# A change to a kernel

A Trainium2 kernel in raw Bass. Each change is traced through the code before it is run; then its result is given, and at the end why.

## The inputs

From the reference program:

~~~python
kernel_name = 'mk_adj_preln_d2_adj_r2_2010b6'
_drawn_inputs = setup_inputs
def setup_inputs(seed: int=0):
    np.random.seed(seed)
    _w = jnp.asarray
    def _rec_inputs():
        import jax
        import jax.numpy as jnp
        _gk = jax.random.key(seed)
        x = -0.000929 + 1 * jax.random.normal(jax.random.fold_in(_gk, 1), (8192, 64), jnp.float32)
        _a = jax.random.bernoulli(jax.random.fold_in(_gk, 2), 0.000244141, (8192, 8192))
        _a = jnp.logical_or(_a, jnp.swapaxes(_a, -1, -2))
        _a = jnp.logical_or(_a, jnp.eye(8192, dtype=bool))
        _af = _a.astype(jnp.float32)
        _af = _af * jax.random.uniform(jax.random.fold_in(_gk, 3), (8192, 8192), jnp.float32, 0.05, 1)
        adj = _af
        return (x, adj)
    x, adj = _rec_inputs()
    def _L0_gnn_setup():
        import jax, jax.numpy as jnp
        import numpy as np
        P_DROP = 0.1
        key = jax.random.key(seed)
        k1, k2, k3 = jax.random.split(key, 3)
        N, D = (8192, 64)
        x = jax.random.normal(k1, (N, D), dtype=jnp.float32)
        adj = jax.random.uniform(k2, (N, N), dtype=jnp.float32)
        u = jax.random.uniform(k3, (N, D), dtype=jnp.float32)
        return {'x': x, 'adj': adj, 'u': u}
    _L0_gnn_all = _L0_gnn_setup()
    _L0_gnn_in = {k: v for k, v in _L0_gnn_all.items() if k in ('u',)}
    del _L0_gnn_all
    def _L1_gnn_setup():
        import jax, jax.numpy as jnp
        import numpy as np
        N = 8192
        F_IN = 64
        F_OUT = 64
        key = jax.random.key(seed)
        k1, k2, k3 = jax.random.split(key, 3)
        inp = jax.random.normal(k1, (N, F_IN), dtype=jnp.float32)
        adj = jax.random.uniform(k2, (N, N), dtype=jnp.float32)
        limit = np.sqrt(6.0 / (F_IN + F_OUT)).astype(np.float32)
        W = jax.random.uniform(k3, (F_IN, F_OUT), dtype=jnp.float32, minval=-limit, maxval=limit)
        b = jnp.zeros((F_OUT,), dtype=jnp.float32)
        return {'input': inp, 'adj': adj, 'W': W, 'b': b}
    _L1_gnn_all = _L1_gnn_setup()
    _L1_gnn_in = {k: v for k, v in _L1_gnn_all.items() if k in ('W', 'b')}
    del _L1_gnn_all
    return {'x': x, 'adj': adj, 'L0_gnn_u': _L0_gnn_in['u'], 'L1_gnn_W': _L1_gnn_in['W'], 'L1_gnn_b': _L1_gnn_in['b']}
def setup_inputs(seed=0):
    import zlib
    import numpy as np
    out = dict(_drawn_inputs(seed))
    spreads = {'L1_gnn_b': (0.0, 0.1)}
    factors = {}
    for name, (base, spread) in spreads.items():
        noise = np.random.default_rng([zlib.crc32(name.encode()), seed]).standard_normal(out[name].shape)
        drawn = base * np.exp(spread * noise) if base else spread * noise
        out[name] = jnp.asarray(drawn.astype(out[name].dtype))
    for name, factor in factors.items():
        out[name] = (out[name] * factor).astype(out[name].dtype)
    return out
~~~

## The kernel

This version passes the check below.

~~~python
import concourse.bass as bass
from concourse import mybir
from contextlib import ExitStack
P = 128
N = 8192
D = 64
BLK = 512
BLOCKS = N // BLK
TILES = BLK // P
PARTS = 1
PART_TILES = TILES // PARTS
PAIRS = BLOCKS // 2
KEPT = 2
SLOTS = 15
AHEAD_ROWS, AHEAD_TO = 3, 10
SUM_BANKS = 4
STEP, BLOCK_LOAD, LANDING, H2_LEAD, ROW_LEAD = 0.858, 2.49, 1.6, 6.0, 10.0
GROUPS = [(0, 1), (1, 2)] + [(k, k + 2) for k in range(2, BLOCKS, 2)]
HALF = N // P // 2
HALF_OF = [k0 * TILES // HALF for k0, _ in GROUPS]
GROUP_OF = {k: g for g, (k0, k1) in enumerate(GROUPS) for k in range(k0, k1)}
BIAS_ROW = 8
DROP = 0.1
EPS = 1e-05
class Item:
    def __init__(self, kind, blocks, k, row=None):
        self.kind, self.blocks, self.k, self.row = kind, blocks, k, row
        self.steps = 2 if kind == "one" else 4
        self.sum = None
class Sum:
    def __init__(self, p, half, n):
        self.p, self.half, self.first, self.ahead = p, half, n, None
def stays(i, k):
    return k <= i // 2 * 2 + 1 + KEPT
def merged(queues, lead):
    total = sum(t.steps * STEP for q in queues for t in q)
    done, now, out = [0] * len(queues), 0.0, []
    while any(d < len(q) for d, q in zip(done, queues)):
        best = None
        for n, q in enumerate(queues):
            if done[n] == len(q):
                continue
            at = (done[n] + 0.5) / len(q)
            if n == len(queues) - 1:
                if now < lead and any(d < len(r) for d, r in zip(done[:-1], queues)):
                    continue
                at = (lead + (total - lead) * at) / total
            if best is None or at < best[0]:
                best = (at, n)
        t = queues[best[1]][done[best[1]]]
        done[best[1]] += 1
        out.append(t)
        now += t.steps * STEP
    return out
def layer_2_of(k, ones, waiting):
    late = []
    if k % 2 == 0:
        other = ones.pop(0)
        late.append(Item("mix", [(k, k), other.blocks[0]], k, k + 1))
    for p in range(PAIRS - 1, -1, -1):
        if 2 * p + 1 <= k:
            t = Item("pair", [(2 * p, k), (2 * p + 1, k)], k)
            if stays(2 * p, k):
                late.append(t)
            else:
                waiting.append((min(k + 2, BLOCKS), t))
    if k + 1 < BLOCKS:
        late.append(Item("both", [(k + 1, k)], k, k + 1))
    return late
def layer_1_of(s):
    far = [j for j in range(s, BLOCKS) if not stays(s, j)]
    near = [j for j in range(s, BLOCKS) if stays(s, j)]
    return [Item("one", [(s, j)], j, s) for j in (near + far if s == 0 else far + near[::-1])]
def first_rows(waiting):
    items, kept, taken, ready = [], [], set(), []
    more, here = [], set()
    array = transfer = 0.0
    def put(t):
        nonlocal array, transfer
        for b in t.blocks:
            if b in here:
                here.discard(b)
            else:
                transfer += BLOCK_LOAD
                array = max(array, transfer + LANDING)
                if t.kind != "pair" and b[1] >= b[0] and stays(*b):
                    here.add(b)
        array += t.steps * STEP
        items.append(t)
    for s in range(AHEAD_ROWS + 1):
        ones = layer_1_of(s)
        own = [Item("both", [(s, j)], j, s) for j in range(s - 1) if (s, j) not in taken]
        if s:
            for t in layer_2_of(s - 1, ones, waiting):
                (kept if all(b in here for b in t.blocks) else more).append(t)
            more += [Item("ahead", [(i, s - 1)], s - 1, i) for i in range(s + 1, AHEAD_TO)]
        own += ones
        while own or any(t.row == s for t in kept + more):
            kept_now = [t for t in kept if ready[t.k] <= array]
            more_now = [t for t in more if ready[t.k] <= array]
            if kept_now and (array < transfer + BLOCK_LOAD + LANDING or not (own or more_now)):
                t = kept_now[0]
            elif more_now:
                t = more_now[0]
            elif own:
                t = own[0]
            else:
                array = min(ready[t.k] for t in kept + more)
                continue
            for queue in (kept, more, own):
                if t in queue:
                    queue.remove(t)
            if t.kind == "ahead":
                taken.add(t.blocks[0])
            put(t)
        ready.append(array + H2_LEAD)
    return items, kept + [t for t in more if t.kind != "ahead"], taken
def order_of_items():
    waiting = []
    items, left, taken = first_rows(waiting)
    for s in range(AHEAD_ROWS + 1, BLOCKS + 1):
        ones = layer_1_of(s)
        both = left + [Item("both", [(s, j)], j, s) for j in range(s - 1) if s < BLOCKS and (s, j) not in taken]
        left = []
        late = layer_2_of(s - 1, ones, waiting)
        again = [t for at, t in waiting if at <= s]
        if s == BLOCKS:
            items += [t for t in again if t.k < s - 1] + late + [t for t in again if t.k == s - 1]
        else:
            work = STEP * sum(t.steps for t in ones + both + late)
            loads = BLOCK_LOAD * (len(ones) + len(both) + 1)
            again = again[:max(0, int((0.97 * work - loads) / (2 * BLOCK_LOAD - 4 * STEP * 0.97)))]
            items += merged([both, ones, again, late], ROW_LEAD)
        waiting = [w for w in waiting if w[1] not in again]
    assert not waiting
    return items
def plan():
    items = order_of_items()
    uses = {}
    for n, t in enumerate(items):
        t.n = n
        for b in t.blocks:
            uses.setdefault(b, []).append(n)
    loads, held = [], {}
    for n, t in enumerate(items):
        t.loads = []
        for b in t.blocks:
            if b in held:
                t.loads.append(held.pop(b))
                continue
            after = [m for m in uses[b] if m > n]
            keep = t.kind != "pair" and after and stays(*b)
            parts = [{"block": b, "part": part, "item": n, "until": after[0] if keep else n} for part in range(PARTS)]
            if keep:
                held[b] = parts
            t.loads.append(parts)
        fresh = [parts for parts in t.loads if parts[0]["item"] == n]
        loads += [parts[part] for part in range(PARTS) for parts in fresh]
    free, holder, count = [-1.0] * SLOTS, [None] * SLOTS, [0] * SLOTS
    for load in loads:
        slot = min(range(SLOTS), key=lambda q: free[q])
        assert free[slot] < load["item"], "a block needs a slot that is still held"
        count[slot] += 1
        load["slot"], load["before"], load["arrived"] = slot, holder[slot], 16 * count[slot]
        holder[slot], free[slot] = load, load["until"] + load["part"] / PARTS
    row_items = {s: [[], []] for s in range(BLOCKS)}
    for n, t in enumerate(items):
        if t.row is not None:
            for half in range(2):
                if t.kind == "one" or (t.kind == "both" and half != t.row % 2) or (t.kind == "mix" and half == 1):
                    row_items[t.row][half].append(n)
    row_first = {s: [h[0] for h in halves] for s, halves in row_items.items()}
    row_last = {s: [h[-1] for h in halves] for s, halves in row_items.items()}
    sums, row_sum = [], {}
    for n, t in enumerate(items):
        if t.kind == "pair":
            t.sum = Sum(t.blocks[0][0] // 2, None, n)
            sums.append(t.sum)
        elif t.kind == "mix":
            t.sum = Sum(t.k // 2, 0, n)
            sums.append(t.sum)
        elif t.kind == "ahead":
            t.sum = Sum(t.row // 2, t.row % 2, n)
            t.sum.ahead = t.row
            sums.append(t.sum)
        elif t.kind == "both":
            if t.row not in row_sum:
                row_sum[t.row] = Sum(t.row // 2, t.row % 2, n)
                sums.append(row_sum[t.row])
            t.sum = row_sum[t.row]
        if t.sum is not None:
            t.sum.last = n
    done, ahead_done = 0, {}
    for q in sorted(sums, key=lambda q: q.last):
        q.earlier = done
        done += 1 if q.ahead is None else 2
        q.done = done
        if q.ahead is not None:
            ahead_done[q.ahead] = done
    bank_free, bank_of = [-1] * SUM_BANKS, [None] * SUM_BANKS
    for q in sums:
        q.bank = min(range(SUM_BANKS), key=lambda b: bank_free[b])
        assert bank_free[q.bank] < q.first, "more open sums than banks"
        q.before = bank_of[q.bank]
        bank_free[q.bank], bank_of[q.bank] = q.last, q
    row_end = {max(last): s for s, last in row_last.items()}
    pair_end = {}
    for q in sums:
        pair_end[q.p] = max(pair_end.get(q.p, -1), q.last)
    finals = sorted(range(PAIRS), key=lambda p: pair_end[p])
    return items, loads, sums, ahead_done, row_first, row_last, row_end, pair_end, finals
def bass_gnn(nc, x, adj, u, w, b, out):
    f32 = mybir.dt.float32
    ALU, ACT, AX = mybir.AluOpType, mybir.ActivationFunctionType, mybir.AxisListType
    items, loads, sums, ahead_done, row_first, row_last, row_end, pair_end, finals = plan()
    closing = {q.last: q for q in sums}
    final_of = {p: n for n, p in enumerate(finals)}
    final_end = {pair_end[p]: p for p in finals}
    first_ahead = min(ahead_done) // 2
    joined_by = {s: n + 1 for n, s in enumerate(sorted(ahead_done))}
    END = len(items)
    with ExitStack() as ctx:
        def sb(name, shape, dt=f32):
            return ctx.enter_context(nc.sbuf_tensor(name, shape, dt))
        def sem(name):
            return ctx.enter_context(nc.semaphore(name))
        blocks = sb("blocks", [P, SLOTS, PART_TILES * BLK])
        features = sb("features", [P, N // P, 2 * D])
        rows = sb("rows", [P, N // P, D])
        acc = sb("acc", [P, PAIRS, BLK])
        ahead = sb("ahead", [P, max(ahead_done) // 2 - first_ahead + 1, BLK])
        sums_sb = sb("sums_sb", [P, 2, BLK])
        fold = sb("fold", [P, D])
        pair_w = sb("pair_w", [P, 2 * D])
        bias = sb("bias", [P, D])
        eps = sb("eps", [P, 1])
        total = sb("total", [P, N // P])
        square = sb("square", [P, N // P])
        dev = sb("dev", [P, N // P])
        total2 = sb("total2", [P, TILES])
        square2 = sb("square2", [P, TILES])
        dev2 = sb("dev2", [P, TILES])
        centred2 = sb("centred2", [P, TILES, D])
        squares2 = sb("squares2", [P, TILES, D])
        u_sb = acc[:, :, :].rearrange("p a (t d) -> p (a t) d", d=D)
        centred = features[:, :, D:2 * D]
        x_squares = features[:, :, 0:D]
        row_sums = ctx.enter_context(nc.psum_tensor("row_sums", [P, 2, BLK], f32))
        turned = ctx.enter_context(nc.psum_tensor("turned", [P, 2, BLK], f32))
        banks = ctx.enter_context(nc.psum_tensor("banks", [P, SUM_BANKS, BLK], f32))
        block_arrived = [sem(f"block_arrived{n}") for n in range(SLOTS)]
        x_arrived = [sem(f"x_arrived{n}") for n in range(2)]
        u_arrived = [sem(f"u_arrived{n}") for n in range(2)]
        weights_arrived = sem("weights_arrived")
        bias_arrived = sem("bias_arrived")
        cleared = sem("cleared")
        constants = sem("constants")
        warm = sem("warm")
        x_step = sem("x_step")
        x_centred = sem("x_centred")
        x_squared = sem("x_squared")
        x_summed = sem("x_summed")
        x_dev = sem("x_dev")
        x_scale = sem("x_scale")
        keep_ready = sem("keep_ready")
        keep_scaled = sem("keep_scaled")
        xd_ready = sem("xd_ready")
        acc_cleared = sem("acc_cleared")
        part_used = sem("part_used")
        row_copied = sem("row_copied")
        row_joined = sem("row_joined")
        turned_ready = sem("turned_ready")
        turned_taken = sem("turned_taken")
        sum_added = sem("sum_added")
        h2_step = sem("h2_step")
        h2_summed = sem("h2_summed")
        h2_dev = sem("h2_dev")
        h2_ready = sem("h2_ready")
        biased = sem("biased")
        rows_ready = sem("rows_ready")
        stored = sem("stored")
        block = ctx.enter_context(nc.Block())
        def tiles_of(k):
            return slice(k * TILES, (k + 1) * TILES)
        def group_tiles(g):
            return slice(GROUPS[g][0] * TILES, GROUPS[g][1] * TILES)
        @block.sync
        def _(sp):
            for n in range(2):
                t = slice(n * HALF, (n + 1) * HALF)
                sp.dma_start(rows[:, t, :], x[:, t, :]).then_inc(x_arrived[n], 16)
                sp.dma_start(u_sb[:, t, :], u[:, t, :]).then_inc(u_arrived[n], 16)
            for load in loads:
                before = load["before"]
                if before is not None:
                    sp.wait_ge(part_used, PARTS * before["until"] + before["part"] + 1)
                i, k = load["block"]
                sp.dma_start(blocks[:, load["slot"], :], adj[(i * BLOCKS + k) * PARTS + load["part"], :, :])\
                    .then_inc(block_arrived[load["slot"]], 16)
            for n, p in enumerate(finals):
                t = slice(2 * p * TILES, (2 * p + 2) * TILES)
                sp.wait_ge(rows_ready, n + 1)
                sp.wait_ge(turned_taken, BLOCKS + n + 1)
                sp.dma_start(out[:, t, :], rows[:, t, :]).then_inc(stored, 16)
            sp.wait_ge(stored, 16 * PAIRS)
        @block.gpsimd
        def _(pool):
            nc.gpsimd.memset(eps[:, :], EPS).then_inc(cleared, 1)
            nc.gpsimd.memset(fold[:, :], 0.0).then_inc(cleared, 1)
            nc.gpsimd.memset(pair_w[:, :], 0.0).then_inc(cleared, 1)
            pool.wait_ge(cleared, 3)
            nc.gpsimd.affine_select(out=fold[:, :], in_=fold[:, :], compare_op=ALU.not_equal, fill=1.0,
                                    base=0, pattern=[[-1, D]], channel_multiplier=1).then_inc(cleared, 1)
            pool.wait_ge(cleared, 4)
            nc.gpsimd.affine_select(out=fold[:, :], in_=fold[:, :], compare_op=ALU.not_equal, fill=1.0,
                                    base=-D, pattern=[[-1, D]], channel_multiplier=1).then_inc(constants, 1)
            pool.dma_start(pair_w[0:D, 0:D], w).then_inc(weights_arrived, 16)
            pool.dma_start(pair_w[D:P, D:2 * D], w).then_inc(weights_arrived, 16)
            for g, (k0, k1) in enumerate(GROUPS):
                t = group_tiles(g)
                pool.wait_ge(u_arrived[HALF_OF[g]], 16)
                nc.gpsimd.tensor_scalar(u_sb[:, t, :], u_sb[:, t, :], DROP, 1.0 / (1.0 - DROP),
                                        ALU.is_ge, ALU.mult).then_inc(keep_ready, 1)
                pool.wait_ge(keep_ready, g + 1)
                pool.wait_ge(x_scale, g + 1)
                shape = [P, (k1 - k0) * TILES, D]
                nc.gpsimd.tensor_tensor(u_sb[:, t, :], u_sb[:, t, :], square[:, t].unsqueeze(2).to_broadcast(shape),
                                        ALU.mult).then_inc(keep_scaled, 1)
            pool.wait_ge(xd_ready, len(GROUPS))
            nc.gpsimd.memset(acc[:, :, :], 0.0).then_inc(acc_cleared, 1)
            nc.gpsimd.memset(ahead[:, :, :], 0.0).then_inc(acc_cleared, 1)
            pool.wait_ge(part_used, PARTS * (max(row_last[BIAS_ROW - 1]) + 1))
            pool.dma_start(bias[:, :], b.rearrange("(a n) -> a n", a=1).to_broadcast([P, D]))\
                .then_inc(bias_arrived, 16)
        @block.scalar
        def _(act):
            def square_x(g):
                t = group_tiles(g)
                act.wait_ge(x_centred, g + 1)
                nc.scalar.activation(x_squares[:, t, :], centred[:, t, :], ACT.Square).then_inc(x_squared, 1)
            def deviation_x(g):
                t = group_tiles(g)
                act.wait_ge(x_summed, g + 1)
                nc.scalar.activation(dev[:, t], square[:, t], ACT.Sqrt, bias=eps[:, 0:1], scale=1.0 / D)\
                    .then_inc(x_dev, 1)
            act.wait_ge(cleared, 1)
            nc.scalar.activation(dev[:, 0:1], eps[:, 0:1], ACT.Sqrt).then_inc(warm, 1)
            act.wait_ge(warm, 1)
            for g in range(len(GROUPS)):
                square_x(g)
                deviation_x(g)
            for s in range(BLOCKS):
                act.wait_ge(part_used, PARTS * (max(row_last[s]) + 1))
                if s >= 2:
                    act.wait_ge(turned_ready, s - 1)
                at = slice(s % 2 * D, s % 2 * D + D) if s in ahead_done else slice(0, P)
                nc.scalar.activation(sums_sb[at, s % 2, :], row_sums[at, s % 2, :], ACT.Copy).then_inc(row_copied, 1)
                act.wait_ge(h2_summed, s + 1)
                nc.scalar.activation(dev2[:, :], square2[:, :], ACT.Sqrt, bias=eps[:, 0:1], scale=1.0 / D)\
                    .then_inc(h2_dev, 1)
        @block.vector
        def _(dve):
            steps = [0]
            def link(instruction):
                steps[0] += 1
                instruction.then_inc(x_step, 1)
                dve.wait_ge(x_step, steps[0])
            def centre_x(g):
                t = group_tiles(g)
                shape = [P, t.stop - t.start, D]
                dve.wait_ge(x_arrived[HALF_OF[g]], 16)
                link(nc.vector.tensor_reduce(total[:, t], rows[:, t, :], AX.X, ALU.add))
                link(nc.vector.tensor_scalar(total[:, t], total[:, t], -1.0 / D, None, ALU.mult))
                nc.vector.tensor_tensor(centred[:, t, :], rows[:, t, :], total[:, t].unsqueeze(2).to_broadcast(shape),
                                        ALU.add).then_inc(x_centred, 1)
            def sum_squares_x(g):
                t = group_tiles(g)
                dve.wait_ge(x_squared, g + 1)
                nc.vector.tensor_reduce(square[:, t], x_squares[:, t, :], AX.X, ALU.add).then_inc(x_summed, 1)
            def scale_x(g):
                t = group_tiles(g)
                dve.wait_ge(x_dev, g + 1)
                nc.vector.reciprocal(square[:, t], dev[:, t]).then_inc(x_scale, 1)
            def drop_x(g):
                t = group_tiles(g)
                dve.wait_ge(keep_scaled, g + 1)
                nc.vector.scalar_tensor_tensor(out=features[:, t, 0:D], in0=centred[:, t, :], scalar=0.0,
                                               in1=u_sb[:, t, :], op0=ALU.max, op1=ALU.mult).then_inc(xd_ready, 1)
            h2_steps = [0]
            def link2(instruction):
                h2_steps[0] += 1
                instruction.then_inc(h2_step, 1)
                dve.wait_ge(h2_step, h2_steps[0])
            def row_of_layer_1(s):
                shape = [P, TILES, D]
                mine = rows[:, tiles_of(s), :]
                bank = turned[:, s % 2, 0:TILES * D].rearrange("p (t d) -> p t d", d=D)
                dve.wait_ge(turned_ready, s + 1)
                nc.vector.tensor_tensor(mine, mine, bank, ALU.add).then_inc(turned_taken, 1)
                dve.wait_ge(turned_taken, s + 1)
                link2(nc.vector.tensor_reduce(total2[:, :], mine, AX.X, ALU.add))
                link2(nc.vector.tensor_scalar(total2[:, :], total2[:, :], -1.0 / D, None, ALU.mult))
                link2(nc.vector.tensor_tensor(centred2[:, :, :], mine, total2[:, :].unsqueeze(2).to_broadcast(shape),
                                              ALU.add))
                link2(nc.vector.tensor_tensor(squares2[:, :, :], centred2[:, :, :], centred2[:, :, :], ALU.mult))
                nc.vector.tensor_reduce(square2[:, :], squares2[:, :, :], AX.X, ALU.add).then_inc(h2_summed, 1)
                if s == BIAS_ROW:
                    dve.wait_ge(bias_arrived, 16)
                if s >= BIAS_ROW:
                    since = rows[:, slice(0 if s == BIAS_ROW else s * TILES, (s + 1) * TILES), :]
                    nc.vector.tensor_tensor(since, since, bias[:, :].unsqueeze(1).to_broadcast(
                        [P, since.shape[1], D]), ALU.add).then_inc(biased, 1)
                dve.wait_ge(h2_dev, s + 1)
                link2(nc.vector.reciprocal(square2[:, :], dev2[:, :]))
                nc.vector.scalar_tensor_tensor(
                    out=features[:, tiles_of(s), D:2 * D], in0=centred2[:, :, :], scalar=0.0,
                    in1=square2[:, :].unsqueeze(2).to_broadcast(shape), op0=ALU.max, op1=ALU.mult)\
                    .then_inc(h2_ready, 1)
            def add_sum(q):
                at = slice(0, P) if q.half is None else slice(q.half * D, (q.half + 1) * D)
                dve.wait_ge(part_used, PARTS * (q.last + 1))
                if q.earlier == 0:
                    dve.wait_ge(acc_cleared, 2)
                else:
                    dve.wait_ge(sum_added, q.earlier)
                nc.vector.tensor_tensor(acc[at, q.p, :], acc[at, q.p, :], banks[at, q.bank, :], ALU.add)\
                    .then_inc(sum_added, 1)
                if q.ahead is not None:
                    at = slice((1 - q.half) * D, (2 - q.half) * D)
                    mine = ahead[at, q.p - first_ahead, :]
                    nc.vector.tensor_tensor(mine, mine, banks[at, q.bank, :], ALU.add).then_inc(sum_added, 1)
            def join_ahead(s):
                at = slice((1 - s % 2) * D, (2 - s % 2) * D)
                dve.wait_ge(part_used, PARTS * (max(row_last[s]) + 1))
                dve.wait_ge(sum_added, ahead_done[s])
                if s >= 2:
                    dve.wait_ge(turned_ready, s - 1)
                nc.vector.tensor_tensor(sums_sb[at, s % 2, :], row_sums[at, s % 2, :],
                                        ahead[at, s // 2 - first_ahead, :], ALU.add).then_inc(row_joined, 1)
            def pair_of_rows(p):
                n = final_of[p]
                mine = rows[:, 2 * p * TILES:(2 * p + 2) * TILES, :].rearrange("p (r t) d -> p r t d", r=2)
                bank = turned[:, n % 2, :].rearrange("p (t r d) -> p r t d", t=TILES, r=2)
                dve.wait_ge(turned_ready, BLOCKS + n + 1)
                if n == 0:
                    dve.wait_ge(biased, BLOCKS - BIAS_ROW)
                nc.vector.tensor_tensor(mine[:, 0, :, :], mine[:, 0, :, :], bank[:, 0, :, :], ALU.add)\
                    .then_inc(rows_ready, 1)
                nc.vector.tensor_tensor(mine[:, 1, :, :], mine[:, 1, :, :], bank[:, 1, :, :], ALU.add)\
                    .then_inc(turned_taken, 1)
            for g in range(len(GROUPS) + 1):
                if g < len(GROUPS):
                    centre_x(g)
                if g:
                    scale_x(g - 1)
                if g < len(GROUPS):
                    sum_squares_x(g)
                if g:
                    drop_x(g - 1)
            for n in range(END + 2):
                if n in closing:
                    add_sum(closing[n])
                if n in row_end and row_end[n] in ahead_done:
                    join_ahead(row_end[n])
                if n - 1 in row_end:
                    row_of_layer_1(row_end[n - 1])
                if n - 1 in final_end:
                    pair_of_rows(final_end[n - 1])
        @block.tensor
        def _(pe):
            def arrived(t, part):
                for parts in t.loads:
                    if parts[part]["item"] == t.n:
                        pe.wait_ge(block_arrived[parts[part]["slot"]], parts[part]["arrived"])
            def tile_of(parts, j):
                at = j % PART_TILES * BLK
                return blocks[:, parts[j // PART_TILES]["slot"], at:at + BLK]
            def layer_1(t, parts, j, half, first, last):
                s, k = t.row, parts[0]["block"][1]
                at = slice(half * D, (half + 1) * D)
                return nc.tensor.matmul(row_sums[at, s % 2, :], features[:, k * TILES + j, 0:D], tile_of(parts, j),
                                        start=first and t.n == row_first[s][half],
                                        stop=last and t.n == row_last[s][half])
            def layer_1_ahead(t, parts, j, half):
                at = slice(half * D, (half + 1) * D)
                return nc.tensor.matmul(banks[at, t.sum.bank, :], features[:, t.k * TILES + j, 0:D],
                                        tile_of(parts, j), start=j == 0, stop=j == TILES - 1)
            def layer_2(t, parts, j, half):
                at = slice(half * D, (half + 1) * D)
                return nc.tensor.matmul(banks[at, t.sum.bank, :], features[:, t.k * TILES + j, D:2 * D],
                                        tile_of(parts, j),
                                        start=t.n == t.sum.first and j == 0,
                                        stop=t.n == t.sum.last and j == TILES - 1)
            def multiply(t):
                s = t.row
                if s is not None and s >= 2 and t.n == min(row_first[s]):
                    pe.wait_ge(row_copied, s - 1)
                    if s - 2 in ahead_done:
                        pe.wait_ge(row_joined, joined_by[s - 2])
                if s == 0:
                    pe.wait_ge(xd_ready, GROUP_OF[t.k] + 1)
                if t.sum is not None:
                    pe.wait_ge(h2_ready, t.k + 1)
                    if t.n == t.sum.first and t.sum.before is not None:
                        pe.wait_ge(sum_added, t.sum.before.done)
                for part in range(PARTS):
                    arrived(t, part)
                    for j in range(part * PART_TILES, (part + 1) * PART_TILES):
                        if t.kind == "one":
                            done = layer_1(t, t.loads[0], j, j % 2, j < 2, j >= TILES - 2)
                        elif t.kind == "both":
                            layer_1(t, t.loads[0], j, 1 - s % 2, j == 0, j == TILES - 1)
                            done = layer_2(t, t.loads[0], j, s % 2)
                        elif t.kind == "ahead":
                            layer_1_ahead(t, t.loads[0], j, 1 - s % 2)
                            done = layer_2(t, t.loads[0], j, s % 2)
                        elif t.kind == "pair":
                            layer_2(t, t.loads[0], j, 0)
                            done = layer_2(t, t.loads[1], j, 1)
                        else:
                            layer_2(t, t.loads[0], j, 0)
                            done = layer_1(t, t.loads[1], j, 1, j == 0, j == TILES - 1)
                    done.then_inc(part_used, 1)
            def turn_row(s):
                if s == 0:
                    pe.wait_ge(constants, 1)
                if s >= 2:
                    pe.wait_ge(turned_taken, s - 1)
                pe.wait_ge(row_copied, s + 1)
                if s in ahead_done:
                    pe.wait_ge(row_joined, joined_by[s])
                for j in range(TILES):
                    for half in range(2):
                        at, nodes = slice(half * D, (half + 1) * D), j * P + half * D
                        done = nc.tensor.matmul(turned[at, s % 2, j * D:(j + 1) * D],
                                                sums_sb[:, s % 2, nodes:nodes + D], fold[:, :], start=True, stop=True)
                done.then_inc(turned_ready, 1)
            def turn_pair(p):
                n = final_of[p]
                if n == 0:
                    pe.wait_ge(weights_arrived, 32)
                pe.wait_ge(turned_taken, BLOCKS + n - 1)
                pe.wait_ge(sum_added, closing[pair_end[p]].done)
                for j in range(TILES):
                    for half in range(2):
                        at, nodes = slice(half * D, (half + 1) * D), j * P + half * D
                        done = nc.tensor.matmul(turned[at, n % 2, j * P:(j + 1) * P],
                                                acc[:, p, nodes:nodes + D], pair_w[:, :], start=True, stop=True)
                done.then_inc(turned_ready, 1)
            for n in range(END + 2):
                if n < END:
                    multiply(items[n])
                if n - 1 in row_end:
                    turn_row(row_end[n - 1])
                if n - 1 in final_end:
                    turn_pair(final_end[n - 1])
def kernel(x, adj, L0_gnn_u, L1_gnn_W, L1_gnn_b):
    import numpy as np
    import concourse.bacc as bacc
    from concourse.bass_utils import run_bass_kernel_spmd
    def by_partition(a):
        return np.ascontiguousarray(np.asarray(a).reshape(N // P, P, D).transpose(1, 0, 2))
    blocks = np.ascontiguousarray(
        np.asarray(adj).reshape(BLOCKS, BLK, BLOCKS, PARTS, PART_TILES, P).transpose(0, 2, 3, 5, 4, 1)
    ).reshape(BLOCKS * BLOCKS * PARTS, P, PART_TILES * BLK)
    arrays = {"x": by_partition(x), "adj": blocks, "u": by_partition(L0_gnn_u),
              "w": np.ascontiguousarray(L1_gnn_W), "b": np.ascontiguousarray(L1_gnn_b)}
    nc = bacc.Bacc("TRN2", target_bir_lowering=False, num_devices=1)
    args = [nc.dram_tensor(f"in_{name}", a.shape, mybir.dt.from_np(a.dtype), kind="ExternalInput").ap()
            for name, a in arrays.items()]
    out = nc.dram_tensor("out", (P, N // P, D), mybir.dt.float32, kind="ExternalOutput").ap()
    bass_gnn(nc, *args, out)
    r = run_bass_kernel_spmd(nc, [{f"in_{name}": a for name, a in arrays.items()}], core_ids=[0])
    return np.ascontiguousarray(r.results[0]["out"].transpose(1, 0, 2)).reshape(N, D)
~~~

## The check

Each version is built for the chip and then run in the instruction-level simulator with its race detector on. The run must end, and the outputs must be finite and agree with the reference within bounds. A version can fail by a data race, a semaphore race, a deadlock, NaN or inf, wrong values, a read of memory that it has not written, or a refusal by the build. The simulator fills memory that was never written with NaN and refuses most reads of bytes that still belong to an earlier tile.

## Change 1, to the kernel above

~~~diff
--- before.py
+++ after.py
@@ -230,6 +230,7 @@
         acc = sb("acc", [P, PAIRS, BLK])
         ahead = sb("ahead", [P, max(ahead_done) // 2 - first_ahead + 1, BLK])
         sums_sb = sb("sums_sb", [P, 2, BLK])
+        quads = sb("quads", [P, BLK])
         fold = sb("fold", [P, D])
         pair_w = sb("pair_w", [P, 2 * D])
         bias = sb("bias", [P, D])
@@ -395,9 +396,14 @@
                 shape = [P, TILES, D]
                 mine = rows[:, tiles_of(s), :]
                 bank = turned[:, s % 2, 0:TILES * D].rearrange("p (t d) -> p t d", d=D)
-                dve.wait_ge(turned_ready, s + 1)
-                nc.vector.tensor_tensor(mine, mine, bank, ALU.add).then_inc(turned_taken, 1)
-                dve.wait_ge(turned_taken, s + 1)
+                dve.wait_ge(row_copied, s + 1)
+                link2(nc.vector.transpose(quads[:, :], sums_sb[:, s % 2, :]))
+                for q in range(4):
+                    for to in range(4):
+                        f = slice(q % 2 * 32, q % 2 * 32 + 32)
+                        at = slice(to * 32, to * 32 + 32)
+                        link2(nc.vector.tensor_tensor(mine[at, :, f], mine[at, :, f],
+                              quads[q * 32:q * 32 + 32, :].rearrange("p (t a f) -> p t a f", a=4, f=32)[:, :, to, :], ALU.add))
                 link2(nc.vector.tensor_reduce(total2[:, :], mine, AX.X, ALU.add))
                 link2(nc.vector.tensor_scalar(total2[:, :], total2[:, :], -1.0 / D, None, ALU.mult))
                 link2(nc.vector.tensor_tensor(centred2[:, :, :], mine, total2[:, :].unsqueeze(2).to_broadcast(shape),
~~~

### Trace

1. The diff, hunk by hunk.
   - Hunk 1 adds the SBUF tensor `quads`, [128, 512] fp32.
   - Hunk 2, in `row_of_layer_1`, removes `wait_ge(turned_ready, s + 1)`, the add from `bank` with its increment of `turned_taken`, and `wait_ge(turned_taken, s + 1)`.
   - It adds `wait_ge(row_copied, s + 1)`, a Vector transpose of `sums_sb[:, s % 2, :]` into `quads`, and 16 linked adds from `quads` into `rows`.

2. Space, in bytes per partition. `blocks` 122880, `features` 32768, `rows` 16384, `acc` 16384, `ahead` 8192 (rows 2 to 9, four pairs), `sums_sb` 4096, small tensors 4892: 204596. With `quads` the total is 206644, against about 208 KiB. It fits.

3. Are the new values right? The Vector transpose works in 32×32 blocks, so quads[32q+i, 32b+f] = sums_sb[32q+f, 32b+i]. With b = 4t + to, the node is 128t + 32to + i, which is partition 32to+i, tile t of `rows`. The feature is 32(q%2)+f. For q=0, to=0 this fills features 0..31 of partitions 0..31; q=2 adds the other half's partial sum to the same place; q=3, to=3 ends with features 32..63 of partitions 96..127. This equals the product with `fold`.

4. Who writes `sums_sb` before the transpose? For s=0 the scalar copy covers 0:128 and raises `row_copied` to 1. For s=5, in `ahead_done`, the copy covers partitions 64:128 and `join_ahead(5)` writes 0:64 on the Vector engine. That producer raises `row_joined`, and no Vector wait on `row_joined` precedes the transpose. Can another wait stand in? `row_copied` orders only the scalar half. The Trainium skill, on VectorE, says DRAIN does not make a same-engine read-after-write safe. This leaves a possible race from row 2 onward if execution gets there.

5. Can scalar row 2 overwrite `sums_sb` slot 0 during the row 0 transpose? The transpose is linked, and `h2_summed` reaches 1 only after the dependent chain. Scalar waits for that in its row 0 body, so this closes. `quads` reuse at row 1 also follows the linked adds.

6. Operands of the adds. The output and in0 are `mine[at, :, f]`, starting at partition 32·to. in1 is `quads[q * 32:q * 32 + 32, :]`, starting at 32·q. Both are SBUF tensors. For q=0, to=0 both starts are 0. For q=0, to=1 they are 32 and 0. For q=3, to=0 they are 0 and 96. Twelve of the 16 adds differ. Is that allowed? The Trainium skill, on VectorE, states that the compiler back end compares start partitions of the SBUF inputs of `tensor_tensor` and refuses unequal ones with NCC_IBIR297. Two neighbouring uses show the contrast: `add_sum` and `join_ahead` combine one SBUF input with one PSUM input, and the old layer-1 add read `bank` in PSUM. The first mismatched pair exists in row 0 of the static program, so it is met by a build that applies this check.

7. Should the build accept it, could the quadrant hang arise? Each new add has a `link2` wait before the next one, so a following Vector instruction is not exposed. That closes.

8. Counts of `turned_taken`. Its remaining increment is in `pair_of_rows`, which first waits `turned_ready` ≥ 17. `turn_row(0)` and `turn_row(1)` need no `turned_taken`, and raise `turned_ready` to 2. `turn_row(2)` still has `wait_ge(turned_taken, s - 1)`, value 1. The count is 0: `pair_of_rows` needs 17 row and pair turns from this same tensor queue. `turn_row(2)` can never pass. If built, the tensor engine stops there, and later `turn_pair` would want 15 as well.

9. How far do other engines get before that stop? Vector row 2 needs `row_copied` 3; scalar row 2 needs `turned_ready` 1, which is met. So `join_ahead(2)` and the transpose of step 4 can run before everything stalls. The race is therefore reachable in simulation, while the stall is certain on every schedule.

10. Ranking: the mismatched input partitions are a property of the instructions and are met at the build. Behind them stand the certain stall at `turn_row(2)` and the join-to-transpose race. The forecast is a refusal by the build, with the deadlock as the main alternative.

Verdict before the run: the build refuses it (chance of passing: 2 in 100).

### Result

The version failed with a data race.

~~~text
RaceCondition: Single-core race (core 0)
READ(sums_sb) without proper synchronization with prior op WRITE(sums_sb) which is DVE instruction #137, but this READ is only synchronized with DVE instructions through #134.
Prior Instruction I-1211 : DVE TensorTensor wait:S[turned_ready]>=1 out=[dt.float32@sums_sb_set+65536:[[1024, 64], [1, 512]]] in=[dt.float32@row_sums_set+65536:[[1024, 64], [1, 512]], dt.float32@ahead_set+131072:[[2048, 64], [1, 512]]] op=AluOpType.add  update:S[row_joined]++1
Current Instruction I-1213 : DVE StreamTranspose wait:S[row_copied]>=3 out=[dt.float32@quads_set:[[512, 128], [1, 512]]] in=[dt.float32@sums_sb_set:[[1024, 128], [1, 512]]]  update:S[h2_step]++1
~~~

## Trying a fix

Step 4: instruction I-1211, `join_ahead(2)`, raises `row_joined`, but the transpose I-1213 waits only on `row_copied` >= 3, so Vector is synchronized through #134, not #137. A `row_joined` wait must precede it. The slips of steps 6 and 8 need mending as well.

~~~diff
--- before.py
+++ after.py
@@ -398,11 +398,17 @@
                 bank = turned[:, s % 2, 0:TILES * D].rearrange("p (t d) -> p t d", d=D)
                 dve.wait_ge(row_copied, s + 1)
-                link2(nc.vector.transpose(quads[:, :], sums_sb[:, s % 2, :]))
+                if s in ahead_done:
+                    dve.wait_ge(row_joined, joined_by[s])
+                nc.vector.transpose(quads[:, :], sums_sb[:, s % 2, :]).then_inc(turned_taken, 1)
+                dve.wait_ge(turned_taken, s + 1)
                 for q in range(4):
                     for to in range(4):
                         f = slice(q % 2 * 32, q % 2 * 32 + 32)
                         at = slice(to * 32, to * 32 + 32)
-                        link2(nc.vector.tensor_tensor(mine[at, :, f], mine[at, :, f],
-                              quads[q * 32:q * 32 + 32, :].rearrange("p (t a f) -> p t a f", a=4, f=32)[:, :, to, :], ALU.add))
+                        moved = (centred2, squares2)[q // 2]
+                        link2(nc.vector.tensor_copy(moved[at, :, f],
+                              quads[q * 32:q * 32 + 32, :].rearrange("p (t a f) -> p t a f", a=4, f=32)[:, :, to, :]))
+                link2(nc.vector.tensor_tensor(mine, mine, centred2[:, :, :], ALU.add))
+                link2(nc.vector.tensor_tensor(mine, mine, squares2[:, :, :], ALU.add))
                 link2(nc.vector.tensor_reduce(total2[:, :], mine, AX.X, ALU.add))
                 link2(nc.vector.tensor_scalar(total2[:, :], total2[:, :], -1.0 / D, None, ALU.mult))
~~~

The added wait covers the join. The transpose supplies the missing 16 counts of `turned_taken`, so `turn_row(2)` passes and the pair counts from 17 hold. One-input copies move the quadrants into `centred2` and `squares2`, free until later in the row, and both adds then start at partition 0. The space total stays 206644. `turn_row` still runs, unread, but keeps `turned_ready` right. The remaining risk is the copies' access patterns or an ordering the removed `turned_ready` wait gave. Chance of passing: 87 in 100.

The patched version passed the check.

The run confirms that the patched version ends with right values and no race; it was not run on a chip. The patch cures the fault. The `row_joined` wait and the mends for steps 6 and 8 were run together, and none was tested alone. It gives up the direct adds for 16 copies and two adds per row, and keeps `turn_row`, whose row results nobody reads. Waiting on `row_joined` at the end of `join_ahead` would also serve.

## Why change 1 failed

The deciding rule, from the message and the Trainium skill on VectorE, is that program order does not make a same-engine read-after-write safe. Before the change the only reader of `sums_sb` was `turn_row`, on the tensor engine, which waits for both writers.

Harm to a chip from this pair is unclear. The skill's held-instruction model would hold the transpose, because its SBUF input and output start in quadrant 0 while the join's start in quadrant 2. That is a model, not a vendor guarantee, and it was not run on a chip. In the odd rows of `ahead_done`, which this version never reaches, the join starts at partition 0, so its start gives the model no reason to hold the transpose.

The trace in hindsight. Step 4 named the right pair, and step 9 showed it reachable. Steps 6 and 10 put a refusal ahead of it: "met at the build". Step 6 itself made this conditional, on "a build that applies this check"; step 10 dropped the condition. The skill page assigns NCC_IBIR297 to the compiler back end, but this build let the mismatched operands through to the simulator.

With the refusal set aside, step 9 had the order: besides its `part_used` and `sum_added` counts, `join_ahead(2)` waits only for `turned_ready` 1, so the transpose is reached before everything stalls at `turn_row(2)`. Step 4 left out the held-instruction model when it spoke of the chip rule.

Step 2's small tensors sum to 3892, not 4892; its totals are right.

The stall of step 8 is real in the code, but no run showed it. The patched version has neither it nor the mismatched adds: the transpose raises `turned_taken`, and one-input copies move the quadrants before the adds.

To carry over. When a reader moves to another engine, list every writer of the bytes it reads and check that the waits order the new reader after each, directly or through another wait, its own engine's earlier writes included. Here `row_copied` covered one half and `row_joined` the other.
